# Conditioned channel mixing, LoRA gated MLP, S4D convolution and per-subject projection

A Trainium2 kernel in raw Bass, and a series of changes to it. Each change is traced through the code, then its result is given.

The kernel takes 32 samples of 64 channels by 1024 steps through four layers, the first two in four chunks of eight samples; the first layer and the last work on pairs of samples through block-diagonal weights in `wbd`. For float32r products it splits fp32 operands into a high part, copied by the scalar engine (for `t_hl` and `act_hi` by the vector engine), and a low part, subtracted by the vector engine (for `w3lo` by GpSimd), and the tensor engine sums three products in PSUM. In the gated MLP the weights arrive as units in two alternating slots of `raw`, and `raw_in`, `hi_done`, `lo_done` and `unit_done` order each slot's load, split, product and reuse. In the last layer each pair is transposed into banks 0 to 3, split into `x2hi` and `x2lo`, multiplied into banks 4 to 7 and copied to `ostage`, with `turned`, `x2_hi`, `x2_lo`, `l3_done` and `out_ready` as its counters. GpSimd gathers most of the per-sample tables by index and adds the identity to the first and last layers' weights, except for the first four pairs of the first layer, where the vector engine adds it.

## The inputs

The reference program's inputs, by name, type and shape:

~~~text
x: float32 [32, 64, 1024]
itok_B_0_15: int32 [32]
itok_B_2_6: int32 [32]
itok_B_78_3631: int32 [32]
itok_B_0_31: int32 [32]
L0_cond_weights: float32 [16, 64, 64]
L1_cond_W_gate: float32 [2752, 1024]
L1_cond_W_up: float32 [2752, 1024]
L1_cond_W_down: float32 [1024, 2752]
L1_cond_A_gate: float32 [1, 16, 16, 1024]
L1_cond_B_gate: float32 [1, 16, 2752, 16]
L1_cond_A_up: float32 [1, 16, 16, 1024]
L1_cond_B_up: float32 [1, 16, 2752, 16]
L1_cond_A_down: float32 [1, 16, 16, 2752]
L1_cond_B_down: float32 [1, 16, 1024, 16]
L2_cond_log_dt: float32 [64]
L2_cond_C: float32 [64, 64, 2]
L2_cond_log_A_real: float32 [64, 64]
L2_cond_A_imag: float32 [64, 64]
L2_cond_D: float32 [64]
L3_cond_weights: float32 [32, 64, 64]
L3_cond_biases: float32 [32, 1, 64]
~~~

## The kernel

This version passes the check below. Parts that the changes do not touch are left out, as marked.

~~~python
from contextlib import ExitStack
import concourse.bass as bass
import numpy as np
from concourse import mybir
ALU = mybir.AluOpType
ACT = mybir.ActivationFunctionType
F32 = mybir.dt.float32
F32R = mybir.dt.float32r
I32 = mybir.dt.int32
P = 128
B, C, T = 32, 64, 1024
F, RANK = 2752, 16
NCOND, NLORA, NSUBJ = 16, 16, 32
NST = 64
NCH = 4
CB = B // NCH
TOK = CB * C
KB = T // P
PAIRS = B // 2
CP = CB // 2
FULL = F // P
REST = F - FULL * P
FB = FULL + 1
GU = 2 * FULL + 1
D0 = 12
HB = CB // 2
HT = TOK // 2
AD0_U, REST_U, AD1_U, DOWN0A_U, AD2_U, DOWN0B_U = range(2 + 2 * FULL, 8 + 2 * FULL)
AD_UNITS = {AD0_U: (0, 8), AD1_U: (8, 15), AD2_U: (15, FB)}
DOWN1_U = DOWN0B_U + 1
UNITS = DOWN1_U + 2 * (KB - 1)
US = UNITS // 2
assert REST * 2 == P and HB * RANK * 2 == P and DOWN1_U % 2 == 0 and TOK == 512
LS = 32
KROW = T + P
TRING, URING = 4, 4
ROUND = 1.5 * 2.0 ** 23
LN2_HI, LN2_LO = 0.693359375, -2.12194440e-4
CONSTS_WBD, CONSTS = 3, 14
TAIL = FULL // 2 + 1
KG_TH, KG_U, KG_V, KG_UE, KG_VE = 23, 32, 36, 37, 38
KG_UV, KG_K = 73, 75
SP_BGU = 2
KA_ALL = 9
TWO_PI = 6.283185
def build(nc, x, cond, lora, length, subj, w0, wgu, wd, agu, ad, bgu, bd, log_dt, c_ri, log_ar, a_im,
          d_skip, w3, bias, out):
    ctx = ExitStack()
    with ctx:
        def sem(name):
            return ctx.enter_context(nc.semaphore(name))
        def dram(name, shape):
            return nc.dram_tensor(name, shape, F32).ap()
# ... lines 54 to 104 left out
            ("x2hi", [P, 2, T], F32R), ("x2lo", [P, 2, T], F32R), ("ostage", [P, 2, T], F32),
            ("w3hi", [P, PAIRS, P], F32R), ("w3lo", [P, PAIRS, P], F32R)])
        RAW_TILES = 2 * 12 * P // T
        ps = ctx.enter_context(nc.psum_tensor("ps", [P, 8, 512], F32))
        GATE, UP, DOWN, TDB = 0, 1, 2, 6
        L0_BANKS = (4, 6, 0, 4)
        ids_in = sem("ids_in")
        par_in = sem("par_in")
        consts = sem("consts")
        w0_first_in = [sem(f"w0_first_in{g}") for g in range(2)]
        w0_in = sem("w0_in")
        w0_ready = [sem(f"w0_ready{i}") for i in range(2)]
        agu_in = [sem(f"agu_in{i}") for i in range(2)]
        bgu_in = [sem(f"bgu_in{i}") for i in range(2)]
        gathered = sem("gathered")
        kg = sem("kernel_step")
        ka = sem("kernel_step_act")
        kp = sem("kernel_step_pe")
        kzero_ready = sem("kzero_ready")
        k_stored = sem("k_stored")
        silu_table = sem("silu_table")
        x_in = [sem(f"x_in{q}") for q in range(CP)]
        l0_done = sem("l0_done")
        l0_hi = sem("l0_hi")
        l0_lo = sem("l0_lo")
        raw_in = [sem(f"raw_in{i}") for i in range(2)]
        hi_done = [sem(f"hi_done{i}") for i in range(2)]
        lo_done = [sem(f"lo_done{i}") for i in range(2)]
        unit_done = [sem(f"unit_done{i}") for i in range(2)]
        t_step = sem("t_step")
        t_ready = sem("t_ready")
        silu_done = sem("silu_done")
        mul_done = sem("mul_done")
        act_hi_done = sem("act_hi_done")
        act_done = sem("act_done")
        res_step = sem("res_step")
        x1_ready = sem("x1_ready")
# ... lines 142 to 162 left out
        def nth(c, u):
            return c * US + (u // 2 + 1)
        xr = x.rearrange("(c q p) t -> c p q t", c=NCH, q=CP)
        outr = out.rearrange("(n p) t -> n p t", p=P)
        def split_views(u):
            i = u % 2
            if u < 2:
                r = raw[:, i, 0:KB, :].rearrange("p a b -> p (a b)").rearrange(
                    "p (b g k r) -> p g b k r", b=HB, g=2, r=RANK)
                v = [t[:, i, 0:KB, :].rearrange("p k (g b r) -> p g b k r", g=2, r=RANK) for t in (whi, wlo)]
                return [(r[:, g], v[0][:, g], v[1][:, g]) for g in range(2)]
            if u in AD_UNITS:
                k0, k1 = AD_UNITS[u]
                n = k1 - k0
                r = raw[:, i, 0:n, :].rearrange("p a b -> p (a b)").rearrange(
                    "p (f b k r) -> p f b k r", f=2, b=HB, r=RANK)
                v = [t[:, i, 0:n, :].rearrange("p k (s b r) -> p s b k r", s=2, r=RANK) for t in (whi, wlo)]
                return [(r[:, f], v[f][:, 0], v[f][:, 1]) for f in range(2)]
            n = KB + 4 if u == REST_U else KB + 2 if u < REST_U else D0
            return [(raw[:, i, 0:n, :], whi[:, i, 0:n, :], wlo[:, i, 0:n, :])]
        @block.sync
        def _(sp):
            def load_x(c):
                for q in range(CP):
                    if not (isinstance(c, int) and c == 0):
                        sp.wait_ge(l0_done, (c - 1) * CP + q + 1)
                    sp.dma_start(xn[:, q, :], xr[c, :, q, :]).then_inc(x_in[q], 16)
            def load_unit(c, u, parts):
                i = u % 2
                sp.wait_ge(lo_done[i], nth(c, u))
                for dst, src in parts:
                    sp.dma_start(dst, src).then_inc(raw_in[i], 16)
            def flat(i, a, b):
                return raw[:, i, :, :].rearrange("p a b -> p (a b)")[:, a:b]
            def load_b(i, k, of, block):
                n = of.shape[1] if block is None else 2
                src = of if block is None else of[:, bass.ds(block, 1), :, :].rearrange("p o f m -> p (o f) m")
                for rows in (slice(0, 64), slice(64, P)):
                    sp.dma_start(raw[rows, i, k:k + n, :], src).then_inc(raw_in[i], 16)
            def gather_a_0():
                sp.wait_ge(ids_in, 48)
                wa = 2 * KB * RANK
                for b in range(HB):
                    k = sp.value_load(ids[0:1, 1, b:b + 1], min_val=0, max_val=NLORA - 1)
                    sp.dma_start(agu_of[0, :, b * wa:(b + 1) * wa], agu[k]).then_inc(agu_in[0], 16)
            def gather_b_0():
                for b in range(CB - SP_BGU, CB):
                    k = sp.value_load(ids[0:1, 1, b:b + 1], min_val=0, max_val=NLORA - 1)
                    rows = slice(b % HB * RANK, b % HB * RANK + RANK)
                    sp.dma_start(bgu_of[0, rows, :, b // HB, :], bgu[k]).then_inc(bgu_in[1], 16)
            def chunk(c, first, last):
                if not first:
                    sp.wait_ge(gathered, (c * CB * 4 + CB * 2) * 16)
                n = HB * 2 * KB * RANK
                for u in range(2):
# ... lines 218 to 223 left out
                if first:
                    sp.wait_ge(bgu_in[0], (CB - SP_BGU) * 16)
                    sp.wait_ge(bgu_in[1], SP_BGU * 16)
                with sp.Fori(0, FULL) as f:
                    for g in range(2):
                        sp.wait_ge(lo_done[g], nth(c, 2) + f)
                        sp.dma_start(raw[:, g, 0:KB, :], wgu[2 * f + g]).then_inc(raw_in[g], 16)
                        load_b(g, KB, bgu_of[c], 2 * f + g)
                def load_a_down(u):
                    k0, k1 = AD_UNITS[u]
                    w = (k1 - k0) * RANK
                    dst = flat(u % 2, 0, CB * w).rearrange("p (b w) -> p b w", w=w)
                    load_unit(c, u, [(dst[:, a:b, :], ad_of[c, :, a:b, k0 * RANK:k1 * RANK])
                                     for a, b in ((0, 3), (3, 6), (6, CB))])
                def load_down_a(i, lb):
                    for k in range(0, D0, D0 // 3):
                        sp.dma_start(raw[:, i, k:k + D0 // 3, :],
                                     wd[lb, :, k:k + D0 // 3, :]).then_inc(raw_in[i], 16)
                def load_down_b(i, lb):
                    sp.dma_start(raw[:, i, 0:FB - D0, :], wd[lb, :, D0:FB, :]).then_inc(raw_in[i], 16)
                    load_b(i, FB - D0, bd_of[c], lb)
# ... lines 245 to 263 left out
                def load_down(lb):
                    for i, load in enumerate((load_down_a, load_down_b)):
                        sp.wait_ge(lo_done[i], nth(c, DOWN1_U) + lb - 1)
                        load(i, lb)
# ... lines 268 to 286 left out
            def load_x1(k0, k1):
                sp.wait_ge(res_step, (NCH - 1) * KB + k1)
                sp.dma_start(x1s[:, 2, k0:k1, :], x1_dram[2, :, k0:k1, :]).then_inc(x1_in, 16)
            kt = bass.AP(k_dram.tensor, 0, [[KROW, C], [1, P], [1, T]])
            def load_toep(h, j):
                sp.dma_start(rtoep[:, j, :], kt[h]).then_inc(toep_in[j], 16)
# ... lines 293 to 307 left out
            for n in range(PAIRS):
                for i in range(2):
                    sp.wait_ge(out_ready[i], n + 1)
                sp.dma_start(outr[n], ostage[:, n % 2, :]).then_inc(out_stored[n % 2], 16)
            for i in range(2):
                sp.wait_ge(out_stored[i], 16 * PAIRS // 2)
        @block.gpsimd
        def _(pool):
            made = [0]
            def const(ins):
                ins.then_inc(consts, 1)
                made[0] += 1
                pool.wait_ge(consts, made[0])
            def select(tile, op, fill, base, pattern, m):
                const(pool.affine_select(out=tile, in_=tile, compare_op=op, fill=fill, base=base,
                                         pattern=pattern, channel_multiplier=m))
# ... lines 324 to 327 left out
            wv = wbd[:, :, :].rearrange("p n (g d) -> p n g d", g=2)
            def gather_w(n, g, key_row, table, landed):
                k = pool.value_load(ids[0:1, key_row, bass.ds(2 * n + g, 1)], min_val=0,
                                    max_val=table.shape[0] - 1)
                pool.dma_start(wv[64 * g:64 * g + 64, bass.ds(n, 1), g, :],
                               table[bass.ds(k, 1)].rearrange("o c d -> c o d")).then_inc(landed, 16)
                return k
            def add_identity(n0, n1):
                w = wbd[:, n0:n1, :]
                return pool.tensor_tensor(w, w, ident[:, :].unsqueeze(1).to_broadcast([P, n1 - n0, P]), ALU.add)
            def gather_b_gate_up(c, half, b, k, landed):
                pool.dma_start(bgu_of[c, bass.ds(b * RANK, RANK), :, half, :], bgu[k]).then_inc(landed, 16)
            def lora_key(c, half, b):
                return pool.value_load(ids[0:1, 1, bass.ds(c * CB + b + half * HB, 1)], min_val=0,
                                       max_val=NLORA - 1)
            def gather_lora(c, half, b, gate_up, down):
                k = lora_key(c, half, b)
                wa = 2 * KB * RANK
                rows = bass.ds(b * RANK, RANK)
                if gate_up:
                    pool.dma_start(agu_of[c, :, bass.ds((b + half * HB) * wa, wa)],
                                   agu[k]).then_inc(gathered, 16)
                    gather_b_gate_up(c, half, b, k, gathered)
                if down:
                    pool.dma_start(ad_of[c, :, b + half * HB, :], ad[k]).then_inc(gathered, 16)
                    pool.dma_start(bd_of[c, rows, :, half, :], bd[k]).then_inc(gathered, 16)
            pool.wait_ge(ids_in, 48)
            with pool.Fori(0, CP) as n:
                gather_w(n, 0, 0, w0, w0_first_in[0])
            for m in (mask4[0:64, :], mask4[64:P, :]):
                const(pool.memset(m, 0.5))
                select(m, ALU.is_ge, 0.0, 0, [[-RANK, HB]], 1)
                select(m, ALU.is_ge, 0.0, RANK - 1, [[RANK, HB]], -1)
            for half in range(2):
                with pool.Fori(0, HB - half * SP_BGU) as b:
                    gather_b_gate_up(0, half, b, lora_key(0, half, b), bgu_in[0])
            def load(dst, src):
                pool.dma_start(dst, src).then_inc(par_in, 16)
# ... lines 366 to 376 left out
            const(pool.memset(ph[0:C, :], 0.25))
            const(pool.memset(ph[C:P, :], 0.0))
            const(pool.memset(e_last[:, :], 0.0))
            select(e_last[:, :], ALU.not_equal, 1.0, 1 - LS, [[0, 1]], 1)
            assert made[0] == CONSTS
            pool.memset(kzero[:, :], 0.0).then_inc(kzero_ready, 1)
            with pool.Fori(CP, PAIRS) as n:
                for g in range(2):
                    gather_w(n, g, 0, w0, w0_in)
            pool.wait_ge(w0_in, 16 * (B - CB))
            add_identity(CP, PAIRS).then_inc(w0_ready[1], 1)
            for half in range(2):
                with pool.Fori(0, HB) as b:
                    gather_lora(0, half, b, False, True)
            pool.wait_ge(gathered, CB * 2 * 16)
            pool.wait_ge(kzero_ready, 1)
            pool.dma_start(k_dram[:, T:KROW], kzero[:, :]).then_inc(k_stored, 16)
            pool.wait_ge(kg, KG_K)
            pool.dma_start(k_dram[:, 0:T].rearrange("h (a j) -> a h j", j=LS),
                           ksb[:, :, :]).then_inc(k_stored, 16)
            with pool.Fori(1, NCH) as c:
                for half in range(2):
                    with pool.Fori(0, HB) as b:
                        gather_lora(c, half, b, True, True)
                pool.wait_ge(gathered, (c * CB * 4 + CB * 2) * 16)
            pool.iota(mask[:, :, :], pattern=[[P, KB], [0, B]], base=0, channel_multiplier=1,
                      allow_small_or_imprecise_dtypes=True).then_inc(mask_ready, 1)
            pool.wait_ge(l0_done, NCH * CP)
            with pool.Fori(0, PAIRS) as n:
                for g in range(2):
                    k = gather_w(n, g, 2, w3, w3_in)
                    pool.dma_start(bcol[64 * g:64 * g + 64, bass.ds(n, 1)],
                                   bias[bass.ds(k, 1), :].rearrange("o d -> d o")).then_inc(w3_in, 16)
            pool.wait_ge(w3_in, 2 * 16 * B)
            add_identity(0, PAIRS).then_inc(w3_ready, 1)
            pool.wait_ge(x1_in, 16 * 5)
            pool.wait_ge(x1_ready, CREDIT_X1 + NCH * KB)
# ... lines 414 to 420 left out
            pool.tensor_tensor(w3lo[:, :, :], wbd[:, :, :], w3hi[:, :, :].bitcast(F32),
                               ALU.subtract).then_inc(w3_lo, 1)
        @block.scalar
        def _(act):
            act.wait_ge(ids_in, 48)
            act.wait_ge(consts, 1)
            for b in range(1, CB, 2):
                k = act.value_load(ids[0:1, 0, b:b + 1], min_val=0, max_val=NCOND - 1)
                act.dma_start(wbd[C:P, b // 2, C:P],
                              w0[bass.ds(k, 1)].rearrange("o c d -> c (o d)")).then_inc(w0_first_in[1], 16)
            wa = 2 * KB * RANK
            for b in range(HB, CB):
                k = act.value_load(ids[0:1, 1, b:b + 1], min_val=0, max_val=NLORA - 1)
                act.dma_start(agu_of[0, :, b * wa:(b + 1) * wa], agu[k]).then_inc(agu_in[1], 16)
            def fn(dst, src, f, scale=1.0):
                act.activation(dst, src, f, scale=scale).then_inc(ka, 1)
            def sine_u():
                act.wait_ge(par_in, 11 * 16)
                act.wait_ge(kg, KG_U)
                fn(uu[:, :, :], uu[:, :, :], ACT.Sin, TWO_PI)
            def sine_u_quarter():
                fn(ux[:, :, :], ux[:, :, :], ACT.Sin, TWO_PI)
            def sines_of_step():
                act.wait_ge(kg, KG_TH)
                fn(s["s1"][:, :], s["w1"][:, :], ACT.Sin, TWO_PI)
                fn(s["c1"][:, :], s["wc"][:, :], ACT.Sin, TWO_PI)
                fn(s["sh"][:, :], s["w1"][:, :], ACT.Sin, TWO_PI / 2)
            def sine_v():
                act.wait_ge(kg, KG_V)
                fn(vv[:, :, :], vv[:, :, :], ACT.Sin, TWO_PI)
            def exp_u():
                act.wait_ge(kg, KG_UE)
                fn(ue[:, :, :], ue[:, :, :], ACT.Exp)
            def exp_v():
                act.wait_ge(kg, KG_VE)
                fn(ve[:, :, :], ve[:, :, :], ACT.Exp)
                fn(s["th"][:, :], s["adt"][:, :], ACT.Tanh, 0.5)
            def hi(c, u):
                i = u % 2
                n = nth(c, u)
                act.wait_ge(raw_in[i], n * 48)
                act.wait_ge(unit_done[i], n)
                for r, w_hi, _ in split_views(u):
                    ins = act.activation(w_hi, r, ACT.Copy)
                ins.then_inc(hi_done[i], 1)
            act.activation(silu[0:1, 0:1], ids[0:1, 0, 0:1].bitcast(F32), ACT.Silu).then_inc(silu_table, 1)
            act.wait_ge(silu_table, 1)
            def chunk(c, first, last):
                act.wait_ge(x1_ready, c * KB + CREDIT_X1)
                for q in range(CP):
                    act.wait_ge(l0_done, c * CP + q + 1)
                    b = L0_BANKS[q]
                    act.activation(xhi[:, :, q * P:(q + 1) * P],
                                   ps[:, b:b + 2, :].rearrange("p b (k m) -> p (b k) m", m=P),
                                   ACT.Copy).then_inc(l0_hi, 1)
                    if first and q == 1:
                        hi(c, 0)
                hi(c, 1)
                if not first:
                    act.dma_start(x1_dram[bass.ds(c - 1, 1), :, KB - 1, :].rearrange("o p t -> (o p) t"),
                                  x1out[:, 1, :]).then_inc(x1_stored[1], 16)
                def width_block(f, after_gate=None, after_up=None):
                    for g, more in ((0, after_gate), (1, after_up)):
                        act.wait_ge(raw_in[g], (nth(c, 2) + f) * 48)
                        act.wait_ge(unit_done[g], nth(c, 2) + f)
                        act.activation(whi[:, g, 0:KB + 2, :], raw[:, g, 0:KB + 2, :],
                                       ACT.Copy).then_inc(hi_done[g], 1)
                        if more is not None:
                            more()
                    act.wait_ge(unit_done[0], nth(c, 2) + f + 1)
                    act.wait_ge(mul_done, c * FB + f + 1)
                    act.activation(silu[:, :], ps[:, GATE, :], ACT.Silu).then_inc(silu_done, 1)
                if first:
                    with act.Fori(0, 4) as f:
                        width_block(f)
                    width_block(4, sine_u, sine_u_quarter)
                    width_block(5, sines_of_step, sine_v)
                    width_block(6, exp_u, exp_v)
                with act.Fori(7 if first else 0, FULL) as f:
                    width_block(f)
                for u in (AD0_U, REST_U, AD1_U, DOWN0A_U):
                    hi(c, u)
                act.wait_ge(unit_done[1], nth(c, REST_U) + 1)
                act.wait_ge(mul_done, c * FB + FULL + 1)
                act.activation(silu[0:REST, :], ps[0:REST, GATE, :], ACT.Silu).then_inc(silu_done, 1)
                hi(c, AD2_U)
                hi(c, DOWN0B_U)
                def store(lb, par):
                    if last:
                        return
                    act.wait_ge(x1_ready, c * KB + lb + (1 + CREDIT_X1))
                    act.dma_start(x1_dram[c, :, lb, :], x1out[:, par, :]).then_inc(x1_stored[par], 16)
                with act.Fori(0, KB // 2 - 1) as h:
                    for par in range(2):
                        for i in range(2):
                            n = nth(c, DOWN1_U) + h * 2 + par
                            act.wait_ge(raw_in[i], n * 48)
                            act.wait_ge(unit_done[i], n)
                            act.activation(whi[:, i, :, :], raw[:, i, :, :], ACT.Copy).then_inc(hi_done[i], 1)
                        store(h * 2 + par, par)
                hi(c, UNITS - 2)
                hi(c, UNITS - 1)
                store(KB - 2, 0)
                if not last:
                    hi(c + 1, 0)
# ... lines 526 to 529 left out
            act.wait_ge(unit_done[1], 1 + NCH * US)
            with act.Fori(0, C // TRING) as g:
                for j in range(TRING):
                    act.wait_ge(toep_in[j], g * 16 + 16)
                    act.wait_ge(conv_done, g * TRING + (j + 1))
                    act.activation(toep[:, j, :], rtoep[:, j, ::-1], ACT.Copy).then_inc(toep_ready, 1)
            act.wait_ge(w3_ready, 1)
            act.activation(w3hi[:, :, :], wbd[:, :, :], ACT.Copy).then_inc(w3_hi, 1)
            def x2_hi_part(n):
                act.wait_ge(turned, n + 1)
                if n >= 2:
                    act.wait_ge(l3_done, n - 1)
                b = 2 * (n % 2)
                act.activation(x2hi[:, n % 2, :], ps[:, b:b + 2, :].rearrange("p a t -> p (a t)"),
                               ACT.Copy).then_inc(x2_hi, 1)
            x2_hi_part(0)
            x2_hi_part(1)
            for n in range(PAIRS):
                act.wait_ge(l3_done, n + 1)
                if n >= 2:
                    act.wait_ge(out_stored[n % 2], 16 * (n // 2))
                act.activation(ostage[:, n % 2, T // 2:T], ps[:, 5 + 2 * (n % 2), :], ACT.Identity,
                               bias=bcol[:, n:n + 1]).then_inc(out_ready[1], 1)
                if n + 2 < PAIRS:
                    x2_hi_part(n + 2)
        @block.tensor
        def _(pe):
            def products(bank, w, nblk, r_hi, r_lo, start, stop, first=0):
                for k in range(first, first + nblk):
                    for n, (wt, r) in enumerate(((whi, r_hi), (whi, r_lo), (wlo, r_hi))):
                        ins = pe.matmul(bank, wt[:, w, k, :], r(k), start=start and k == first and n == 0,
                                        stop=stop and k == first + nblk - 1 and n == 2)
                return ins
            def s4d_kernel():
                pe.wait_ge(kg, KG_UV)
                per_bank = 512 // LS
                for h in range(C):
                    hb = h % per_bank
                    ins = pe.matmul(ps[0:LS, 4 + h // per_bank, hb * LS:(hb + 1) * LS], uu[:, h, :],
                                    vv[:, h, :], start=True, stop=True)
                ins.then_inc(kp, 1)
            def chunk(c, first):
                pe.wait_ge(w0_ready[0 if first else 1], 1)
                for q in range(CP):
                    pe.wait_ge(x_in[q], c * 16 + 16)
                    if q == 3:
                        pe.wait_ge(l0_lo, c * CP + 1)
                    b = L0_BANKS[q]
                    for k in range(KB):
                        ins = pe.matmul(ps[:, b + k // 4, (k % 4) * P:(k % 4) * P + P],
                                        xn[:, q, k * P:(k + 1) * P],
                                        wbd[:, bass.ds(c * CP + q, 1), :].rearrange("p o d -> p (o d)"),
                                        start=True, stop=True)
                    ins.then_inc(l0_done, 1)
                pe.wait_ge(x1_ready, c * KB + CREDIT_X1)
                for u in range(2):
                    pe.wait_ge(l0_lo, c * CP + 2 * u + 2)
                    pe.wait_ge(lo_done[u], nth(c, u) + 1)
                    t0 = u * TOK // 2
                    products(ps[:, DOWN + u, 0:TOK // 2], u, KB, lambda k: xhi[:, k, t0:t0 + TOK // 2],
                             lambda k: xlo[:, k, t0:t0 + TOK // 2], True, True).then_inc(unit_done[u], 1)
                def x_hi(k):
                    return xhi[:, k, :]
                def x_lo(k):
                    return xlo[:, k, :]
# ... lines 595 to 600 left out
                def width_block(f):
                    pe.wait_ge(silu_done, c * FB + f + 1)
                    pe.wait_ge(lo_done[0], nth(c, 2) + f + 1)
                    products(ps[:, GATE, :], 0, KB, x_hi, x_lo, True, False)
                    pe.wait_ge(t_ready, c * 5 + 5)
                    lora_b(ps[:, GATE, :], 0, KB, 0).then_inc(unit_done[0], 1)
                    pe.wait_ge(mul_done, c * FB + f + 1)
                    pe.wait_ge(lo_done[1], nth(c, 2) + f + 1)
                    products(ps[:, UP, :], 1, KB, x_hi, x_lo, True, False)
                    lora_b(ps[:, UP, :], 1, KB, 1).then_inc(unit_done[1], 1)
# ... lines 611 to 616 left out
                def a_down(u):
                    k0, k1 = AD_UNITS[u]
                    pe.wait_ge(act_done, c * FB + k1 + 1)
                    pe.wait_ge(lo_done[u % 2], nth(c, u) + 1)
                    for k in range(k0, k1):
                        for half in range(2):
# ... lines 623 to 626 left out
                            if k < FULL:
                                ins = pe.matmul(ps[0:P // 2, TDB + half, 0:HT], w[:, 0:P // 2],
                                                act_lo[:, k, cols], start=False, stop=False)
                    ins.then_inc(unit_done[u % 2], 1)
                def rests():
                    i = REST_U % 2
                    pe.wait_ge(silu_done, c * FB + FULL + 1)
                    pe.wait_ge(lo_done[i], nth(c, REST_U) + 1)
                    products(ps[:, GATE, :], i, KB, x_hi, x_lo, True, False)
                    lora_b(ps[:, GATE, :], i, KB, 0, stop=False)
                    lora_b(ps[:, GATE, :], i, KB + 2, 1).then_inc(unit_done[i], 1)
                def down_a(i, par, lb, n):
                    pe.wait_ge(x1_ready, c * KB + lb + (CREDIT_X1 - 1))
                    pe.wait_ge(lo_done[i], n)
                    products(ps[:, DOWN + par, :], i, D0, lambda k: act_hi[:, k, :], lambda k: act_lo[:, k, :],
                             True, False).then_inc(unit_done[i], 1)
                def down_b(i, par, n):
                    bank = ps[:, DOWN + par, :]
                    pe.wait_ge(lo_done[i], n)
                    products(bank, i, FULL - D0, lambda k: act_hi[:, D0 + k, :],
                             lambda k: act_lo[:, D0 + k, :], False, False)
                    for wt in (whi, wlo):
                        pe.matmul(bank, wt[:, i, FULL - D0, :], act_hi[:, FULL, :], start=False, stop=False)
                    pe.wait_ge(t_ready, c * 5 + 6)
                    lora_b(bank, i, FB - D0, 0).then_inc(unit_done[i], 1)
                a_down(AD0_U)
                rests()
# ... lines 654 to 657 left out
                def down(lb, par):
                    down_a(0, par, lb, nth(c, DOWN1_U) + lb)
                    down_b(1, par, nth(c, DOWN1_U) + lb)
# ... lines 661 to 667 left out
            with pe.Fori(0, C // TRING) as g:
                for j in range(TRING):
# ... lines 670 to 673 left out
                    y = ps[:, j % 2, 0:KB * B]
                    u = ug[:, j % URING, :, :].rearrange("p l b -> p (l b)")
                    for d in range(KB):
                        ins = pe.matmul(y[:, d * B:], toep[:, j, d * P:(d + 1) * P], u[:, 0:(KB - d) * B],
                                        start=d == 0, stop=d == KB - 1)
                    ins.then_inc(conv_done, 1)
            pe.wait_ge(x2_done, C + CREDIT_Y)
            pe.wait_ge(w3_ready, 1)
            def turn(n):
                if n >= 2:
                    pe.wait_ge(x2_lo, n - 1)
                for k in range(KB):
                    ins = pe.transpose(ps[:, 2 * (n % 2) + k // 4, (k % 4) * P:(k % 4) * P + P],
                                       x1s[:, n // CP, k, (n % CP) * P:(n % CP) * P + P], ident[:, :])
                ins.then_inc(turned, 1)
            turn(0)
            turn(1)
            for n in range(PAIRS):
                pe.wait_ge(x2_lo, n + 1)
                if n == 0:
                    pe.wait_ge(w3_lo, 1)
                if n >= 2:
                    for i in range(2):
                        pe.wait_ge(out_ready[i], n - 1)
                for k in range(2):
                    for m, (w, x2) in enumerate(((w3hi, x2hi), (w3hi, x2lo), (w3lo, x2hi))):
                        ins = pe.matmul(ps[:, 4 + 2 * (n % 2) + k, :], w[:, n, :],
                                        x2[:, n % 2, k * 512:(k + 1) * 512], start=m == 0, stop=m == 2)
                ins.then_inc(l3_done, 1)
                if n + 2 < PAIRS:
                    turn(n + 2)
        @block.vector
        def _(dve):
            for i in range(2):
                dve.sem_inc(lo_done[i], 1)
                dve.sem_inc(unit_done[i], 1)
                dve.sem_inc(x1_stored[i], 16)
            dve.sem_inc(silu_done, 1)
# ... lines 712 to 719 left out
            step = [0]
            def did(ins):
                ins.then_inc(kg, 1)
                step[0] += 1
            def after(n=None):
                dve.wait_ge(kg, step[0] if n is None else n)
            def per_h(t):
                return t[:, :].unsqueeze(2).to_broadcast([P, C, LS])
            powers = jj[:, :].unsqueeze(1).to_broadcast([P, C, LS])
            tt, ts, stt = dve.tensor_tensor, dve.tensor_scalar, dve.scalar_tensor_tensor
            def a(n):
                return s[n][:, :]
            dve.wait_ge(consts, CONSTS_WBD)
            for g in range(2):
                dve.wait_ge(w0_first_in[g], 16 * CP)
            tt(wbd[:, 0:CP, :], wbd[:, 0:CP, :], ident[:, :].unsqueeze(1).to_broadcast([P, CP, P]),
               ALU.add).then_inc(w0_ready[0], 1)
            def step_exponents_and_angles():
                dve.wait_ge(par_in, 11 * 16)
                xe, ke, re_, pe_, te = (t[:, :, :] for t in (ex_x, ex_k, ex_r, ex_p, ex_t))
                did(ts(ke, xe, float(1 / np.log(2)), None, ALU.mult))
                after()
                did(ts(te, ke, ROUND, -ROUND, ALU.add, ALU.add))
                after()
                did(ts(ke, te, -126.0, 127.0, ALU.max, ALU.min))
                after()
                did(stt(re_, ke, -LN2_HI, xe, ALU.mult, ALU.add))
                after()
                did(stt(re_, ke, -LN2_LO, re_, ALU.mult, ALU.add))
                did(ts(te, ke, 127.0, 2.0 ** 23, ALU.add, ALU.mult))
                after()
                did(dve.tensor_copy(ex_i[:, :, :], te))
                did(ts(pe_, re_, 1 / 5040, None, ALU.mult))
                for k in (720, 120, 24, 6, 2, 1):
                    after()
                    did(stt(pe_, pe_, 1 / k, re_, ALU.add, ALU.mult))
                after()
                did(stt(ex_x[:, :, :], pe_, 1.0, ex_i[:, :, :].bitcast(F32), ALU.add, ALU.mult))
                after()
                did(stt(a("adt"), a("ea"), -1.0, a("dt_"), ALU.mult, ALU.mult))
                did(stt(a("w1"), a("aim"), 1 / (2 * np.pi), a("dt_"), ALU.mult, ALU.mult))
                after()
                did(ts(a("tmp"), a("w1"), ROUND, -ROUND, ALU.add, ALU.add))
                did(ts(a("adt32"), a("adt"), float(LS), None, ALU.mult))
                after()
                did(tt(a("w1"), a("w1"), a("tmp"), ALU.subtract))
                after()
                did(ts(a("wc"), a("w1"), 0.25, None, ALU.add))
                after()
                did(ts(a("em"), a("wc"), ROUND, -ROUND, ALU.add, ALU.add))
                after()
                did(tt(a("wc"), a("wc"), a("em"), ALU.subtract))
                assert step[0] == KG_TH, step
                did(ts(a("w2"), a("w1"), float(LS), None, ALU.mult))
                after()
                did(ts(a("tmp"), a("w2"), ROUND, -ROUND, ALU.add, ALU.add))
                after()
                did(tt(a("w2"), a("w2"), a("tmp"), ALU.subtract))
                after()
            def u_angles():
                did(tt(uu[:, :, :], per_h(s["w2"]), powers, ALU.mult))
                after()
                did(ts(ux[:, :, :], uu[:, :, :], 0.25, None, ALU.add))
                did(ts(ve[:, :, :], uu[:, :, :], ROUND, -ROUND, ALU.add, ALU.add))
                after()
# ... lines 785 to 799 left out
            def v_angles_to_turns_and_u_exponents():
                did(tt(vv[:, :, :], vv[:, :, :], ve[:, :, :], ALU.subtract))
                assert step[0] == KG_V, step
                after()
                did(tt(ue[:, :, :], per_h(s["adt32"]), powers, ALU.mult))
                assert step[0] == KG_UE, step
            def v_exponents():
                did(tt(ve[:, :, :], per_h(s["adt"]), powers, ALU.mult))
                assert step[0] == KG_VE, step
# ... lines 809 to 851 left out
            def magnitudes_of_v_and_u():
                did(tt(vv[:, :, :], vv[:, :, :], ve[:, :, :], ALU.mult))
                did(tt(uu[:, :, :], uu[:, :, :], ue[:, :, :], ALU.mult))
                after()
            def u_times_c():
                did(tt(ux[:, :, :], ux[:, :, :], ue[:, :, :], ALU.mult))
                did(tt(uu[:, :, :], uu[:, :, :], per_h(s["be"]), ALU.mult))
                after()
            def sum_of_u():
                did(tt(ux[:, :, :], ux[:, :, :], per_h(s["al"]), ALU.mult))
                after()
                did(tt(uu[:, :, :], uu[:, :, :], ux[:, :, :], ALU.add))
                assert step[0] == KG_UV, step
# ... lines 865 to 867 left out
                                    ps[0:LS, 4:8, :].rearrange("p a b -> p (a b)")))
                after()
                did(stt(ksb[:, :, LS - 1], dd[:, :], e_last[:, 0:1], ksb[:, :, LS - 1], ALU.mult, ALU.add))
                assert step[0] == KG_K, step
                after()
            def f32(t):
                return t.bitcast(F32)
            def lo(c, u):
                i = u % 2
                dve.wait_ge(hi_done[i], nth(c, u))
                for r, w_hi, w_lo in split_views(u):
                    ins = tt(w_lo, r, f32(w_hi), ALU.subtract)
                ins.then_inc(lo_done[i], 1)
            TS0 = 0
            TSC = 10
            def lora_t_gate_up(c, u):
                n = c * TSC + TS0 + 3 * u
                dve.wait_ge(t_ready, c * 5 + 1)
                cols = slice(u * HT, u * HT + HT)
                tt(t32[:, cols].rearrange("p (b n) -> p b n", n=C),
                   ps[:, DOWN + u, 0:HT].rearrange("p (b n) -> p b n", n=C),
                   mask4[:, :].unsqueeze(2).to_broadcast([P, HB, C]), ALU.mult).then_inc(t_step, 1)
                dve.wait_ge(t_step, n + 1)
                for g in range(2):
                    mine = slice(64 * g, 64 * g + 64)
                    dve.tensor_copy(t_hl[mine, g, u, :], t32[mine, cols]).then_inc(t_step, 1)
                for g in range(2):
                    mine, other = slice(64 * g, 64 * g + 64), slice(64 - 64 * g, P - 64 * g)
                    dve.wait_ge(t_step, n + 2 + g)
                    tt(t_hl[other, g, u, :], t32[mine, cols], f32(t_hl[mine, g, u, :]),
                       ALU.subtract).then_inc(t_ready, 1)
            def lora_t_down(c):
                n = c * TSC + TS0 + 6
# ... lines 901 to 912 left out
                dve.wait_ge(t_step, n + 4)
                tt(t_hl[64:P, 0, :, :], halves, f32(t_hl[0:64, 0, :, :]), ALU.subtract).then_inc(t_ready, 1)
            full = slice(0, P)
            def gate_up(c, f, rows, up):
# ... lines 917 to 926 left out
                dve.wait_ge(act_hi_done, n + 1)
                tt(a_lo, act32[rows, :], f32(a_hi), ALU.subtract).then_inc(act_done, 1)
            def residual(c, lb, par, last):
                dve.wait_ge(unit_done[1], nth(c, DOWN0B_U) + lb + 1)
                if last:
                    dve.wait_ge(res_step, c * KB + lb + 1)
# ... lines 933 to 942 left out
            def fold_x0(lb):
                tt(x1s[:, NCH - 1, bass.ds(lb, 1), :], f32(xhi[:, bass.ds(lb, 1), :]),
                   f32(xlo[:, bass.ds(lb, 1), :]), ALU.add).then_inc(res_step, 1)
            def chunk(c, first, last):
# ... lines 947 to 983 left out
                lo(c, AD0_U)
                dve.wait_ge(unit_done[1], nth(c, REST_U - 2) + 1)
                gate_up(c, FULL - 1, full, ps[:, UP, :])
                lo(c, REST_U)
# ... lines 988 to 991 left out
                lo(c, DOWN0B_U)
                dve.wait_ge(unit_done[0], nth(c, AD2_U) + 1)
                lora_t_down(c)
                if first:
# ... lines 996 to 998 left out
                with dve.Fori(0, KB // 2 - 1) as h:
                    for par in range(2):
                        lb = h * 2 + par
                        for i in range(2):
                            dve.wait_ge(hi_done[i], nth(c, DOWN1_U) + lb)
                            tt(wlo[:, i, :, :], raw[:, i, :, :], f32(whi[:, i, :, :]),
                               ALU.subtract).then_inc(lo_done[i], 1)
                            if i == 0:
                                residual(c, lb, par, last)
# ... lines 1008 to 1031 left out
                    dve.wait_ge(conv_done, h + (1 + CREDIT_CONV))
                    dve.wait_ge(x2_done, h + (1 + CREDIT_Y - 2))
                    tt(yv[:, j, :, :], ps[:, j, 0:KB * B].rearrange("p (l b) -> p l b", b=B), mask[:, :, :],
                       ALU.mult).then_inc(y_done, 1)
                    dve.wait_ge(y_done, h + (1 + CREDIT_Y))
                    xh = x1h[:, :, :, :, h]
                    tt(xh, xh, yv[:, j, :, :].rearrange("p l (c b) -> p l c b", c=NCH),
                       ALU.add).then_inc(x2_done, 1)
            def x2_lo_part(n):
                dve.wait_ge(x2_hi, n + 1)
                if n >= 2:
                    dve.wait_ge(l3_done, n - 1)
                b = 2 * (n % 2)
                tt(x2lo[:, n % 2, :], ps[:, b:b + 2, :].rearrange("p a t -> p (a t)"),
                   f32(x2hi[:, n % 2, :]), ALU.subtract).then_inc(x2_lo, 1)
            x2_lo_part(0)
            x2_lo_part(1)
            for n in range(PAIRS):
                dve.wait_ge(l3_done, n + 1)
                if n >= 2:
                    dve.wait_ge(out_stored[n % 2], 16 * (n // 2))
                ts(ostage[:, n % 2, 0:T // 2], ps[:, 4 + 2 * (n % 2), :], bcol[:, n:n + 1], None,
                   ALU.add).then_inc(out_ready[0], 1)
                if n + 2 < PAIRS:
                    x2_lo_part(n + 2)
def kernel(x, itok_B_0_15, itok_B_2_6, itok_B_78_3631, itok_B_0_31, L0_cond_weights, L1_cond_W_gate,
           L1_cond_W_up, L1_cond_W_down, L1_cond_A_gate, L1_cond_B_gate, L1_cond_A_up, L1_cond_B_up,
           L1_cond_A_down, L1_cond_B_down, L2_cond_log_dt, L2_cond_C, L2_cond_log_A_real, L2_cond_A_imag,
# ... lines 1060 to 1064 left out
    def gate_up_blocks(gate, up, axis_rows):
        g, u = gate[:, :cut].reshape(-1, FULL, P), up[:, :cut].reshape(-1, FULL, P)
        return np.stack([g, u], 2).reshape(-1, 2 * FULL, P)
# ... lines 1068 to 1094 left out
    aps = {k[3:]: nc.dram_tensor(k, v.shape, mybir.dt.from_np(v.dtype), kind="ExternalInput").ap()
           for k, v in arrays.items()}
    out = nc.dram_tensor("out", (B * C, T), F32, kind="ExternalOutput").ap()
# ... lines 1098 to 1101 left out
~~~

## The check

Each version is built for the chip and then run in the instruction-level simulator with its race detector on. The run must end, and the outputs must be finite and agree with the reference within bounds. A version can fail by a data race (a PSUM bank conflict among them), a semaphore race, a deadlock, NaN or inf, wrong values, a read of memory that it has not written, or a refusal by the build. The simulator fills memory that was never written with NaN and refuses most reads of bytes that still belong to an earlier tile.

## Change 1, to the kernel above

~~~diff
--- before.py
+++ after.py
@@ -536,16 +536,16 @@
             act.wait_ge(w3_ready, 1)
             act.activation(w3hi[:, :, :], wbd[:, :, :], ACT.Copy).then_inc(w3_hi, 1)
             def x2_hi_part(n):
-                act.wait_ge(turned, n + 1)
-                if n >= 2:
-                    act.wait_ge(l3_done, n - 1)
-                b = 2 * (n % 2)
-                act.activation(x2hi[:, n % 2, :], ps[:, b:b + 2, :].rearrange("p a t -> p (a t)"),
-                               ACT.Copy).then_inc(x2_hi, 1)
+                for k in range(2):
+                    act.wait_ge(turned, 2 * n + k + 1)
+                    if n >= 2:
+                        act.wait_ge(l3_done, 2 * n - 3 + k)
+                    act.activation(x2hi[:, n % 2, k * 512:(k + 1) * 512], ps[:, 2 * (n % 2) + k, :],
+                                   ACT.Copy).then_inc(x2_hi, 1)
             x2_hi_part(0)
             x2_hi_part(1)
             for n in range(PAIRS):
-                act.wait_ge(l3_done, n + 1)
+                act.wait_ge(l3_done, 2 * n + 2)
                 if n >= 2:
                     act.wait_ge(out_stored[n % 2], 16 * (n // 2))
                 act.activation(ostage[:, n % 2, T // 2:T], ps[:, 5 + 2 * (n % 2), :], ACT.Identity,
@@ -680,26 +680,27 @@
             pe.wait_ge(x2_done, C + CREDIT_Y)
             pe.wait_ge(w3_ready, 1)
             def turn(n):
-                if n >= 2:
-                    pe.wait_ge(x2_lo, n - 1)
-                for k in range(KB):
-                    ins = pe.transpose(ps[:, 2 * (n % 2) + k // 4, (k % 4) * P:(k % 4) * P + P],
-                                       x1s[:, n // CP, k, (n % CP) * P:(n % CP) * P + P], ident[:, :])
-                ins.then_inc(turned, 1)
+                for half in range(2):
+                    if n >= 2:
+                        pe.wait_ge(x2_lo, 2 * n - 3 + half)
+                    for k in range(KB // 2):
+                        ins = pe.transpose(ps[:, 2 * (n % 2) + half, k * P:(k + 1) * P],
+                                           x1s[:, n // CP, half * (KB // 2) + k, (n % CP) * P:(n % CP) * P + P],
+                                           ident[:, :])
+                    ins.then_inc(turned, 1)
             turn(0)
             turn(1)
             for n in range(PAIRS):
-                pe.wait_ge(x2_lo, n + 1)
                 if n == 0:
                     pe.wait_ge(w3_lo, 1)
-                if n >= 2:
-                    for i in range(2):
-                        pe.wait_ge(out_ready[i], n - 1)
                 for k in range(2):
+                    pe.wait_ge(x2_lo, 2 * n + k + 1)
+                    if n >= 2:
+                        pe.wait_ge(out_ready[k], n - 1)
                     for m, (w, x2) in enumerate(((w3hi, x2hi), (w3hi, x2lo), (w3lo, x2hi))):
                         ins = pe.matmul(ps[:, 4 + 2 * (n % 2) + k, :], w[:, n, :],
                                         x2[:, n % 2, k * 512:(k + 1) * 512], start=m == 0, stop=m == 2)
-                ins.then_inc(l3_done, 1)
+                    ins.then_inc(l3_done, 1)
                 if n + 2 < PAIRS:
                     turn(n + 2)
         @block.vector
@@ -1038,16 +1039,17 @@
                     tt(xh, xh, yv[:, j, :, :].rearrange("p l (c b) -> p l c b", c=NCH),
                        ALU.add).then_inc(x2_done, 1)
             def x2_lo_part(n):
-                dve.wait_ge(x2_hi, n + 1)
-                if n >= 2:
-                    dve.wait_ge(l3_done, n - 1)
-                b = 2 * (n % 2)
-                tt(x2lo[:, n % 2, :], ps[:, b:b + 2, :].rearrange("p a t -> p (a t)"),
-                   f32(x2hi[:, n % 2, :]), ALU.subtract).then_inc(x2_lo, 1)
+                for k in range(2):
+                    dve.wait_ge(x2_hi, 2 * n + k + 1)
+                    if n >= 2:
+                        dve.wait_ge(l3_done, 2 * n - 3 + k)
+                    half = slice(k * 512, (k + 1) * 512)
+                    tt(x2lo[:, n % 2, half], ps[:, 2 * (n % 2) + k, :], f32(x2hi[:, n % 2, half]),
+                       ALU.subtract).then_inc(x2_lo, 1)
             x2_lo_part(0)
             x2_lo_part(1)
             for n in range(PAIRS):
-                dve.wait_ge(l3_done, n + 1)
+                dve.wait_ge(l3_done, 2 * n + 1)
                 if n >= 2:
                     dve.wait_ge(out_stored[n % 2], 16 * (n // 2))
                 ts(ostage[:, n % 2, 0:T // 2], ps[:, 4 + 2 * (n % 2), :], bcol[:, n:n + 1], None,
~~~

The change runs the last layer's transpose, split and matmul in 512-column halves, so `turned`, `x2_hi`, `x2_lo` and `l3_done` each count two steps per pair. Two things are to be checked: whether each rewritten threshold names the half that its buffer reuse depends on, and whether waiting on `out_ready[k]` alone protects the bank that half `k` of the matmuls overwrites.

Half `k` of pair `n` brings each of `turned`, `x2_hi`, `x2_lo` and `l3_done` to `2 * n + k + 1`. For pair `n - 2` that is `2 * n - 3 + k`. `turn` awaits this value on `x2_lo` before it overwrites bank `2 * (n % 2) + half`, and both split parts await it on `l3_done` before they overwrite their 512 columns of `x2hi` or `x2lo`. Since each `x2_lo` step follows the `x2_hi` step of the same half, the scalar engine's read of the bank is over as well. Every threshold names the half it reuses.

Half `k` of the matmuls writes bank `4 + 2 * (n % 2) + k`. Banks 4 and 6 are read by the vector engine's `ts`, which raises `out_ready[0]`; banks 5 and 7 by the scalar engine's `Identity`, which raises `out_ready[1]`. So `out_ready[k]` at `n - 1` frees the bank in question. In return the vector engine awaits `2 * n + 1` and the scalar engine `2 * n + 2`, the counts of the banks they read.

Verdict: it passes the check.

Result: the version passed the check.

## Change 2, on top of change 1

~~~diff
--- before.py
+++ after.py
@@ -29,6 +29,7 @@
 AD_UNITS = {AD0_U: (0, 8), AD1_U: (8, 15), AD2_U: (15, FB)}
 DOWN1_U = DOWN0B_U + 1
 UNITS = DOWN1_U + 2 * (KB - 1)
+PIECED = (0, 1, AD0_U, REST_U, AD1_U, DOWN0A_U, AD2_U, DOWN0B_U)
 US = UNITS // 2
 assert REST * 2 == P and HB * RANK * 2 == P and DOWN1_U % 2 == 0 and TOK == 512
 LS = 32
@@ -129,6 +130,7 @@
         l0_lo = sem("l0_lo")
         raw_in = [sem(f"raw_in{i}") for i in range(2)]
         hi_done = [sem(f"hi_done{i}") for i in range(2)]
+        hi_first = sem("hi_first_piece")
         lo_done = [sem(f"lo_done{i}") for i in range(2)]
         unit_done = [sem(f"unit_done{i}") for i in range(2)]
         t_step = sem("t_step")
@@ -178,8 +180,11 @@
                     "p (f b k r) -> p f b k r", f=2, b=HB, r=RANK)
                 v = [t[:, i, 0:n, :].rearrange("p k (s b r) -> p s b k r", s=2, r=RANK) for t in (whi, wlo)]
                 return [(r[:, f], v[f][:, 0], v[f][:, 1]) for f in range(2)]
-            n = KB + 4 if u == REST_U else KB + 2 if u < REST_U else D0
-            return [(raw[:, i, 0:n, :], whi[:, i, 0:n, :], wlo[:, i, 0:n, :])]
+            n = KB + 2 if u < REST_U else D0
+            pieces = (slice(0, n // 2), slice(n // 2, n)) if u in PIECED else (slice(0, n),)
+            return [(raw[:, i, k, :], whi[:, i, k, :], wlo[:, i, k, :]) for k in pieces]
+        def first_pieces(c, u):
+            return c * len(PIECED) + PIECED.index(u) + 1
         @block.sync
         def _(sp):
             def load_x(c):
@@ -460,9 +465,10 @@
                 n = nth(c, u)
                 act.wait_ge(raw_in[i], n * 48)
                 act.wait_ge(unit_done[i], n)
-                for r, w_hi, _ in split_views(u):
-                    ins = act.activation(w_hi, r, ACT.Copy)
-                ins.then_inc(hi_done[i], 1)
+                *first, (r, w_hi, _) = split_views(u)
+                for r0, w0_hi, _ in first:
+                    act.activation(w0_hi, r0, ACT.Copy).then_inc(hi_first, 1)
+                act.activation(w_hi, r, ACT.Copy).then_inc(hi_done[i], 1)
             act.activation(silu[0:1, 0:1], ids[0:1, 0, 0:1].bitcast(F32), ACT.Silu).then_inc(silu_table, 1)
             act.wait_ge(silu_table, 1)
             def chunk(c, first, last):
~~~

The change splits `split_views` for the `REST_U`, `DOWN0A_U` and `DOWN0B_U` units into two pieces and has `hi` count first pieces in a new semaphore, `hi_first`. Two things are to be checked: whether `D0` blocks equal the `KB + 4` blocks that `REST_U` had, and whether `hi_done`, raised by the last piece alone, still covers both pieces that `lo` reads.

`KB` is 1024 / 128 = 8, so `KB + 4` is 12, and `D0` is 12. For `REST_U` the test `u < REST_U` is false and `n` becomes `D0`, the same 12 blocks. `n // 2` cuts them into blocks 0 to 5 and 6 to 11, with no gap and no overlap. Units 62 and 63, which also go through `hi`, are outside `PIECED` and keep one slice, so `*first` is empty for them.

`hi` waits on `raw_in[i]` and `unit_done[i]` ahead of its first piece, so both copies read landed data and overwrite blocks that the tensor engine has finished with. The first copy raises `hi_first`, the last raises `hi_done[i]`. The Trainium skill's page "PSUM — Partial Sum Buffer" states that ScalarE's queue is strict FIFO, so the last copy finishes behind the first, as it already had to for the two views of units 0 and 1. `hi_done[i]` still rises once per unit, as `nth(c, u)` counts, and `lo` waits for it ahead of both subtractions. `lo` does not look at `hi_first`.

Verdict: it passes the check.

Result: the version passed the check.

## Change 3, to the kernel above

~~~diff
--- before.py
+++ after.py
@@ -353,7 +353,7 @@
                     pool.dma_start(bd_of[c, rows, :, half, :], bd[k]).then_inc(gathered, 16)
             pool.wait_ge(ids_in, 48)
             with pool.Fori(0, CP) as n:
-                gather_w(n, 0, 0, w0, w0_first_in[0])
+                gather_w(n, 0, 0, w0, w0_in)
             for m in (mask4[0:64, :], mask4[64:P, :]):
                 const(pool.memset(m, 0.5))
                 select(m, ALU.is_ge, 0.0, 0, [[-RANK, HB]], 1)
~~~

The change makes the first `CP` gathers of `w0` on the GpSimd queue increment `w0_in` instead of `w0_first_in[0]`. Two things are to be checked: whether the vector engine's wait for `w0_first_in[0]` to reach `16 * CP` can still be met, and whether `w0_in` at `16 * (B - CB)` still means that the gathers for pairs `CP` to `PAIRS` have landed.

`pool.Fori(0, CP)` makes four gathers of 16, together the 64 that the vector engine awaits on `w0_first_in[0]`. The change sends all 64 to `w0_in`, so that wait has lost the increments it counts, and the vector engine stops there. A standstill shows only when nothing can move any more. GpSimd, whose `consts` waits are met by its own instructions, goes on to its wait on `w0_in`.

That wait asks for 16 × (32 - 8) = 384. `pool.Fori(CP, PAIRS)` supplies 12 × 2 × 16 = 384, but the first four gathers now add 64, for 448 in all. A count does not say whose increments it holds: 384 is met by the second loop alone, or by 64 from the first and 320 from the second, with four gathers for pairs 4 to 15 still outstanding. `add_identity(CP, PAIRS)` may then run on blocks of `wbd` that a DMA has yet to fill. The wait is a semaphore race, and it is met while other engines still run, ahead of the deadlock.

Verdict: it fails with a semaphore race.

Result: the version failed with a semaphore race.

~~~text
SemaphoreRace: Pool (I-1036) waits for semaphore $105 w0_in >= 384, which can be met by Pool (I-869) (incremented it to 16), Pool (I-869) (incremented it to 32), Pool (I-869) (incremented it to 48), Pool (I-869) (incremented it to 64), Pool (I-1006) (incremented it to 80), Pool (I-1032) (incremented it to 96), Pool (I-1006) (incremented it to 112), Pool (I-1032) (incremented it to 128), Pool (I-1006) (incremented it to 144), Pool (I-1032) (incremented it to 160), Pool (I-1006) (incremented it to 176), Pool (I-1032) (incremented it to 192), Pool (I-1006) (incremented it to 208), Pool (I-1032) (incremented it to 224), Pool (I-1006) (incremented it to 240), Pool (I-1032) (incremented it to 256), Pool (I-1006) (incremented it to 272), Pool (I-1032) (incremented it to 288), Pool (I-1006) (incremented it to 304), Pool (I-1032) (incremented it to 320), Pool (I-1006) (incremented it to 336), Pool (I-1032) (incremented it to 352), Pool (I-1006) (incremented it to 368), Pool (I-1032) (incremented it to 384) and also by Pool (I-1006) (incremented it to 80), Pool (I-1032) (incremented it to 96), Pool (I-1006) (incremented it to 112), Pool (I-1032) (incremented it to 128), Pool (I-1006) (incremented it to 144), Pool (I-1032) (incremented it to 160), Pool (I-1006) (incremented it to 176), Pool [cut]
~~~

## Change 4, to the kernel above

~~~diff
--- before.py
+++ after.py
@@ -111,9 +111,9 @@
         ids_in = sem("ids_in")
         par_in = sem("par_in")
         consts = sem("consts")
-        w0_first_in = [sem(f"w0_first_in{g}") for g in range(2)]
+        w0_first_in = sem("w0_first_in")
         w0_in = sem("w0_in")
-        w0_ready = [sem(f"w0_ready{i}") for i in range(2)]
+        w0_ready = sem("w0_ready")
         agu_in = [sem(f"agu_in{i}") for i in range(2)]
         bgu_in = [sem(f"bgu_in{i}") for i in range(2)]
         gathered = sem("gathered")
@@ -353,7 +353,7 @@
                     pool.dma_start(bd_of[c, rows, :, half, :], bd[k]).then_inc(gathered, 16)
             pool.wait_ge(ids_in, 48)
             with pool.Fori(0, CP) as n:
-                gather_w(n, 0, 0, w0, w0_first_in[0])
+                gather_w(n, 0, 0, w0, w0_in)
             for m in (mask4[0:64, :], mask4[64:P, :]):
                 const(pool.memset(m, 0.5))
                 select(m, ALU.is_ge, 0.0, 0, [[-RANK, HB]], 1)
@@ -383,8 +383,8 @@
             with pool.Fori(CP, PAIRS) as n:
                 for g in range(2):
                     gather_w(n, g, 0, w0, w0_in)
-            pool.wait_ge(w0_in, 16 * (B - CB))
-            add_identity(CP, PAIRS).then_inc(w0_ready[1], 1)
+            pool.wait_ge(w0_in, 16 * (B - CP))
+            add_identity(CP, PAIRS).then_inc(w0_ready, 1)
             for half in range(2):
                 with pool.Fori(0, HB) as b:
                     gather_lora(0, half, b, False, True)
@@ -427,7 +427,7 @@
             for b in range(1, CB, 2):
                 k = act.value_load(ids[0:1, 0, b:b + 1], min_val=0, max_val=NCOND - 1)
                 act.dma_start(wbd[C:P, b // 2, C:P],
-                              w0[bass.ds(k, 1)].rearrange("o c d -> c (o d)")).then_inc(w0_first_in[1], 16)
+                              w0[bass.ds(k, 1)].rearrange("o c d -> c (o d)")).then_inc(w0_first_in, 16)
             wa = 2 * KB * RANK
             for b in range(HB, CB):
                 k = act.value_load(ids[0:1, 1, b:b + 1], min_val=0, max_val=NLORA - 1)
@@ -569,7 +569,7 @@
                                     vv[:, h, :], start=True, stop=True)
                 ins.then_inc(kp, 1)
             def chunk(c, first):
-                pe.wait_ge(w0_ready[0 if first else 1], 1)
+                pe.wait_ge(w0_ready, 1 if first else 2)
                 for q in range(CP):
                     pe.wait_ge(x_in[q], c * 16 + 16)
                     if q == 3:
@@ -730,10 +730,10 @@
             def a(n):
                 return s[n][:, :]
             dve.wait_ge(consts, CONSTS_WBD)
-            for g in range(2):
-                dve.wait_ge(w0_first_in[g], 16 * CP)
+            dve.wait_ge(w0_in, 16 * CP)
+            dve.wait_ge(w0_first_in, 16 * CP)
             tt(wbd[:, 0:CP, :], wbd[:, 0:CP, :], ident[:, :].unsqueeze(1).to_broadcast([P, CP, P]),
-               ALU.add).then_inc(w0_ready[0], 1)
+               ALU.add).then_inc(w0_ready, 1)
             def step_exponents_and_angles():
                 dve.wait_ge(par_in, 11 * 16)
                 xe, ke, re_, pe_, te = (t[:, :, :] for t in (ex_x, ex_k, ex_r, ex_p, ex_t))
~~~

The change makes `w0_first_in` and `w0_ready` single semaphores, counts the first GpSimd gathers of `w0` in `w0_in`, and adjusts the waits. Two things are to be checked: whether `w0_in` at `16 * CP` means that exactly the first `CP` gathers have landed, and whether `w0_ready` at 1 means that the vector engine's identity add on `wbd[:, 0:CP, :]` is done.

`w0_in` gets 64 from `pool.Fori(0, CP)`, four gathers of 16, and 384 from `pool.Fori(CP, PAIRS)`, 24 gathers of 16. The vector engine awaits 64. GpSimd's own wait on it, 16 × 28 = 448, stands behind both loops, so the later gathers are issued whether or not the vector engine has passed. The Trainium skill's page "DMA: Bandwidth & Descriptors" states that a DMA's engines each post their own +1, and that early completions of a later DMA can fill a count meant for an earlier one. So 64 may include increments of pair 4 while one of the first four gathers is still landing, and the add on `wbd[:, 0:CP, :]` reads unfilled blocks. This is a semaphore race on `w0_in`.

`w0_ready` at 1 can come from the vector engine's add or from `add_identity(CP, PAIRS)`, which waits for `w0_in` and not for that add. That is a second race, but a later one: GpSimd raises `w0_ready` only once `w0_in` stands at 448, long past 64.

Verdict: it fails with a semaphore race.

Result: the version failed with a semaphore race.

~~~text
SemaphoreRace: Pool (I-1006) increments semaphore 104:w0_in from 64 to 80 and is not ordered after DVE (I-3990)'s wait for it >= 64, which can be met by Pool (I-869) (incremented it to 16), Pool (I-869) (incremented it to 32), Pool (I-869) (incremented it to 48), Pool (I-869) (incremented it to 64) and also by Pool (I-869) (incremented it to 32), Pool (I-869) (incremented it to 48), Pool (I-869) (incremented it to 64) and this update: on hardware the wait may pass after either.
~~~
